# A change to a kernel

A Trainium2 kernel in raw Bass. Each change is traced through the code before it is run; then its result is given, and at the end why.

## The inputs

From the reference program:

~~~python
kernel_name = 'mk_audio_tower_d1_tok_audfeat256_r4_729b77'
~~~

The reference program's inputs, by name, type and shape:

~~~text
x: float32 [64, 250, 64]
L0_tok_w_real: float32 [64, 64, 16]
L0_tok_w_imag: float32 [64, 64, 16]
L0_tok_phases: float32 [16]
L0_attn_ln_w: float32 [2, 64]
L0_attn_ln_b: float32 [2, 64]
L0_attn_in_w: float32 [2, 64, 256]
L0_attn_in_b: float32 [2, 256]
L0_attn_conv_w: float32 [2, 4, 128]
L0_attn_conv_b: float32 [2, 128]
L0_attn_xproj_w: float32 [2, 128, 144]
L0_attn_dtproj_w: float32 [2, 16, 128]
L0_attn_dtproj_b: float32 [2, 128]
L0_attn_A_log: float32 [2, 128, 64]
L0_attn_D_param: float32 [2, 128]
L0_attn_out_w: float32 [2, 128, 64]
L0_attn_out_b: float32 [2, 64]
L0_ffn_gate_w: float32 [64, 8]
L0_ffn_gate_b: float32 [8]
L0_ffn_W1: float32 [8, 64, 128]
L0_ffn_b1: float32 [8, 128]
L0_ffn_W2: float32 [8, 128, 64]
L0_ffn_b2: float32 [8, 64]
~~~

## The kernel

This version passes the check below. Parts that the changes do not touch are left out, as marked.

~~~python
from contextlib import ExitStack
import concourse.bass as bass
from concourse import mybir
ALU = mybir.AluOpType
ACT = mybir.ActivationFunctionType
AX = mybir.AxisListType
F32 = mybir.dt.float32
F32R = mybir.dt.float32r
EPS = 1e-5
PI = 3.14159265358979
ROUND = 12582912.0
TWO_PI_HI = 6.28125
# ... lines 13 to 15 left out
def audio_tower(nc, x, w_real, w_imag, phases, ln_w, ln_b, in_w, in_b, conv_w, conv_b, xproj_w,
                dtproj_w, dtproj_b, D_param, out_w, out_b, gate_w, gate_b, W1, b1, W2, b2, out):
    B, S, CIN = x.shape
    COUT, _, K = w_real.shape
    SO = S - K + 1
    NL, D, DI2 = in_w.shape
    DI = DI2 // 2
    DS = (xproj_w.shape[2] - dtproj_w.shape[1]) // 2
    RK = dtproj_w.shape[1]
    E, _, H = W1.shape
    G = 4
    NCH = B // G
    UI = S // 2
    U = (SO + 1) // 2
    JT = K // 2 + 1
# ... lines 31 to 36 stand in the diff
    with ExitStack() as ctx:
        def sb(name, shape, dt=F32):
            return ctx.enter_context(nc.sbuf_tensor(name, shape, dt))
        def sem(name):
            return ctx.enter_context(nc.semaphore(name))
        bank = [ctx.enter_context(nc.psum_tensor(f"bank{i}", [128, 512], F32)) for i in range(8)]
        HEAD = bank[0]
        RING = [[bank[1], bank[2]], [bank[3], bank[4]]]
        HID = [bank[5], bank[6]]
        YB = bank[7]
        ident = sb("ident", [128, 128])
# ... lines 48 to 52 left out
        b1c = vcol[:, 6 * NL:6 * NL + E]
# ... lines 54 to 66 left out
        inh = sb("inh", [128, NL, DI2], F32R)
        inl = sb("inl", [128, NL, DI2], F32R)
# ... lines 69 to 76 left out
        owd = sb("owd", [DI, NL, D])
        obr = sb("obr", [U, NL, D])
# ... lines 79 to 82 left out
        rank = sb("rank", [U, E])
        w1f = sb("w1f", [128, E, H])
# ... lines 85 to 91 stand in the diff
        r1m = sb("r1m", [U, NB])
        xs = sb("xs", [UI, G, 128])
# ... lines 94 to 96 left out
        ct = sb("ct", [U, TD])
# ... lines 98 to 110 left out
        base = sb("base", [U, 2, TD])
        base_t = sb("base_t", [U, 2, TD])
        at = [sb(f"at{i}", [128, 2 * HALF], F32R) for i in range(3)]
# ... lines 114 to 136 left out
        lsel = sb("lsel", [U, NB, E])
        lsh = sb("lsh", [U, NB, E])
        lex = sb("lex", [U, NB, E])
# ... lines 140 to 147 stand in the diff
        s_w = sem("weights_in")
        s_id = sem("ident_ready")
        s_pz = sem("pool_consts")
# ... lines 151 to 161 left out
        weights_ready = sem("weights_ready")
        s_x = sem("x_in")
        s_out = sem("out_stored")
        xt_ready = sem("xt_ready")
        xh_ready = sem("xh_ready")
        xl_ready = sem("xl_ready")
        conv_done = sem("conv_done")
        cf_ready = sem("cf_ready")
        t1_done = sem("t1_done")
        c_saved = sem("c_saved")
        ln_sum = [sem(f"ln_sum{i}") for i in range(3)]
        ln_d = [sem(f"ln_d{i}") for i in range(3)]
        ln_sq = [sem(f"ln_sq{i}") for i in range(3)]
        ln_ve = [sem(f"ln_ve{i}") for i in range(3)]
        ln_var = [sem(f"ln_var{i}") for i in range(3)]
        ln_small = [sem(f"ln_small{i}") for i in range(3)]
        ln_a = [sem(f"ln_a{i}") for i in range(3)]
        ln_hi = [sem(f"ln_hi{i}") for i in range(3)]
        ln_lo = [sem(f"ln_lo{i}") for i in range(3)]
        base_part = [sem(f"base_part{i}") for i in range(2)]
        base_ready = [sem(f"base_ready{i}") for i in range(2)]
        t2_done = [sem(f"t2_done{i}") for i in range(3)]
        at_a = [sem(f"at_a{i}") for i in range(3)]
        at_b = [sem(f"at_b{i}") for i in range(3)]
        in_done = [sem(f"in_done{i}") for i in range(2)]
        xc_ready = [sem(f"xc_ready{i}") for i in range(2)]
        sg_ready = [sem(f"sg_ready{i}") for i in range(2)]
        u0_ready = [sem(f"u0_ready{i}") for i in range(2)]
        bc_done = [sem(f"bc_done{i}") for i in range(2)]
        bm_ready = [sem(f"bm_ready{i}") for i in range(2)]
        bcp_ready = [sem(f"bcp_ready{i}") for i in range(2)]
        bc_ready = [sem(f"bc_ready{i}") for i in range(2)]
        dt_done = [sem(f"dt_done{i}") for i in range(2)]
# ... lines 195 to 197 left out
        dt_ready = [sem(f"dt_ready{i}") for i in range(2)]
        u1_ready = [sem(f"u1_ready{i}") for i in range(2)]
        o0_done = [sem(f"o0_done{i}") for i in range(2)]
        o1_done = [sem(f"o1_done{i}") for i in range(2)]
        zy_ready = [sem(f"zy_ready{i}") for i in range(2)]
        zb_ready = [sem(f"zb_ready{i}") for i in range(2)]
        z_ready = [sem(f"z_ready{i}") for i in range(2)]
        gate_done = sem("gate_done")
        lgt_ready = sem("lgt_ready")
        lsh_ready = sem("lsh_ready")
        lex_ready = sem("lex_ready")
        gate_step = sem("gate_step")
        cw_ready = sem("cw_ready")
        cwT_done = sem("cwT_done")
        cwT_ready = sem("cwT_ready")
        b2_done = sem("b2_done")
        acc_init = sem("acc_init")
        hid_done = sem("hid_done")
        gelu_done = sem("gelu_done")
# ... lines 217 to 222 stand in the diff
            (vrow[2 * NL:3 * NL, :], conv_w[:, conv_w.shape[1] - 1, :]),
            (vrow[3 * NL:4 * NL, :], conv_b),
            (vrow[4 * NL:5 * NL, :], dtproj_b),
            (vrow[5 * NL:6 * NL, :], D_param),
            (vrow[6 * NL:6 * NL + E, :], b1),
            (wr_s[:, :], w_real.rearrange("o i k -> o (i k)")),
            (wi_s[:, :], w_imag.rearrange("o i k -> o (i k)")),
            (ph[:, 0, :], phases.rearrange("(a k) -> a k", a=1).broadcast_to([COUT, K])),
# ... lines 231 to 239 left out
        for h in range(2):
            weight_loads.append((vrow[6 * NL + E:7 * NL + E, h * D:(h + 1) * D], ln_w))
            weight_loads.append((vrow[7 * NL + E:8 * NL + E, h * D:(h + 1) * D], ln_b))
            weight_loads.append((inw[h * D:(h + 1) * D, :, :], in_w.rearrange("l d n -> d l n")))
            weight_loads.append((gwf[h * D:(h + 1) * D, :], gate_w))
            weight_loads.append((w1f[h * D:(h + 1) * D, :, :], W1.rearrange("e d h -> d e h")))
        NW = 16 * (len(weight_loads) + NB)
        @block.sync
        def _(sp):
            for dst, src in weight_loads:
# ... lines 250 to 258 stand in the diff
                sp.dma_start(out_pairs[:, bass.ds(c * G, G), :],
# ... lines 260 to 274 stand in the diff
            for e in range(E):
                pool.memset(rank[:, e:e + 1], float(E - e)).then_inc(s_pz, 1)
            pool.memset(ident[:, :], 0.0).then_inc(s_id, 1)
# ... lines 278 to 284 stand in the diff
            def td(a):
                return a.rearrange("u (n d) -> u n d", d=D)
# ... lines 287 to 293 stand in the diff
                pool.wait_ge(ln_small[i], c * n + 1)
                pool.tensor_tensor(r1q[:, :], lnr[:, i, :], lnr[:, i, :], ALU.mult).then_inc(ln_small[i], 1)
                pool.wait_ge(ln_small[i], c * n + 2)
                pool.tensor_tensor(r1v[:, :], r1q[:, :], lnvar[:, i, :], ALU.mult).then_inc(ln_small[i], 1)
                pool.wait_ge(ln_small[i], c * n + 3)
                pool.tensor_tensor(r1m[:, :], r1v[:, :], inv_d[:, :], ALU.mult).then_inc(ln_small[i], 1)
                pool.wait_ge(ln_small[i], c * n + 4)
                pool.tensor_tensor(r1w[:, :], r1m[:, :], eps[:, :], ALU.add).then_inc(ln_small[i], 1)
                pool.wait_ge(ln_small[i], c * n + 5)
                pool.tensor_tensor(r2[:, :], r1w[:, :], nhalf[:, :], ALU.pow).then_inc(ln_small[i], 1)
                pool.wait_ge(ln_small[i], c * n + 6)
# ... lines 305 to 382 stand in the diff
                                   bias=bias_g[:, l:l + 1]).then_inc(sg_ready[l], 1)
# ... lines 384 to 434 stand in the diff
            def link(ins):
                steps[0] += 1
                ins.then_inc(v_w, 1)
                dve.wait_ge(v_w, steps[0])
            dve.wait_ge(s_w, NW)
# ... lines 440 to 486 left out
            dve.nop().then_inc(weights_ready, 1)
            def td(a):
                return a.rearrange("u (n d) -> u n d", d=D)
            def bcast(a, w=D):
# ... lines 491 to 530 stand in the diff
                ln_center(i, c, src)
                ln_variance(i, c)
                ln_scale(i, c)
                ln_split(i, c)
# ... lines 535 to 563 stand in the diff
                    cols = slice(h * HALF, (h + 1) * HALF)
                    dve.wait_ge(ex_ready[l], 2 * c + h + 1)
                    dve.tensor_scalar(ex[l][:, cols], ex[l][:, cols], SOFTPLUS_CAP, None, ALU.min)\
                        .then_inc(exc_ready[l], 1)
            def steps_of_time(l, c):
# ... lines 569 to 575 stand in the diff
                    dve.wait_ge(u0_ready[l], 2 * c + h + 1)
                    dve.tensor_tensor(dt[l][:, cols], dt[l][:, cols], u0[l][:, cols], ALU.mult)\
                        .then_inc(u1_ready[l], 1)
# ... lines 579 to 585 stand in the diff
                dve.tensor_tensor(td(zy[l][:, :]), td(RING[l][1][0:U, :]), bcast(bc[l][:, :]), ALU.mult)\
# ... lines 587 to 597 stand in the diff
                at_step = [0]
                def link(ins):
# ... lines 600 to 604 left out
                ranks = rank[:, :].rearrange("u (a e) -> u a e", a=1).broadcast_to([U, NB, E])
                dve.wait_ge(gate_done, c + 1)
# ... lines 607 to 613 stand in the diff
                link(dve.reduce_max(lkx[:, :], lcd[:, :, :], AX.X))
                link(dve.tensor_tensor(lhot[:, :, :], lcd[:, :, :], spread(lkx), ALU.is_equal))
                link(dve.scalar_tensor_tensor(lg2[:, :, :], lhot[:, :, :], LOGIT_DROP, lgt[:, :, :], ALU.mult, ALU.add))
                link(dve.reduce_max(lmx2[:, :], lg2[:, :, :], AX.X))
                link(dve.tensor_tensor(leq2[:, :, :], lg2[:, :, :], spread(lmx2), ALU.is_equal))
                link(dve.tensor_tensor(lcd2[:, :, :], leq2[:, :, :], ranks, ALU.mult))
                link(dve.reduce_max(lkx2[:, :], lcd2[:, :, :], AX.X))
                link(dve.tensor_tensor(lhot2[:, :, :], lcd2[:, :, :], spread(lkx2), ALU.is_equal))
                dve.tensor_tensor(lsel[:, :, :], lhot[:, :, :], lhot2[:, :, :], ALU.add)
                dve.wait_ge(lex_ready, c + 1)
                link(dve.reduce_sum(lsm[:, :], lex[:, :, :], AX.X))
# ... lines 625 to 661 stand in the diff
            pe.wait_ge(s_w, NW)
            pe.transpose(bank[6][:, 0:NV], vrow[:, :], ident[0:NV, 0:NV]).then_inc(vcol_done, 1)
            pe.wait_ge(vcol_ready, 1)
            for l in range(NL):
                for h in range(2):
                    mm = pe.matmul(bank[3][:, 2 * l + h:2 * l + h + 1], inw[0:D, l, h * DI:(h + 1) * DI],
                                   lnb[0:D, l:l + 1], start=True, stop=True)
            mm.then_inc(inbias_done, 1)
            for l in range(NL):
                mm = pe.transpose(bank[4][0:RK, l * DI:(l + 1) * DI], xpw[:, l, 0:RK], ident[:, :])
            mm.then_inc(xpT_done, 1)
            pe.wait_ge(xpT_ready, 1)
            for l in range(NL):
                mm = pe.matmul(bank[5][:, l * DI:(l + 1) * DI], xpT[:, l, :], dpw[:, l, :], start=True, stop=True)
            mm.then_inc(wdt_done, 1)
            pe.wait_ge(wk_ready, 1)
            for j in range(JT):
                for p in range(2):
                    mm = pe.transpose(bank[j // 4][:, (j % 4) * 128 + p * COUT:(j % 4) * 128 + (p + 1) * COUT],
                                      wk[:, 2 * j + 1 - p:2 * j + 3 - p, :].rearrange("o k i -> o (k i)"),
                                      ident[0:COUT, 0:COUT])
            mm.then_inc(cwp_done, 1)
            pe.wait_ge(weights_ready, 1)
            def cols(n):
# ... lines 686 to 692 stand in the diff
            def conv(c):
                pe.wait_ge(xl_ready, c + 1)
                n = 0
                for w, v in ((cwh, xh), (cwh, xl), (cwl, xh)):
                    for j in range(JT):
                        mm = pe.matmul(HEAD[:, 0:G * U], w[:, j, :], v[:, :, j:j + U],
                                       start=(n == 0), stop=(n == 3 * JT - 1))
                        n += 1
                mm.then_inc(conv_done, 1)
            def transpose_c(c):
                pe.wait_ge(cf_ready, c + 1)
                for g in range(G):
                    mm = pe.transpose(HEAD[0:U, g * 128:(g + 1) * 128], cf[:, g, :], ident[:, :])
                mm.then_inc(t1_done, 1)
            def transpose_rows(i, c, to):
# ... lines 708 to 730 stand in the diff
                    pe.wait_ge(sg_ready[l], 2 * c + h + 1)
                    for n in range(G):
                        mm = pe.matmul(RING[l][h][0:U, n * 128:(n + 1) * 128], xc[l][:, cols(h * G + n)],
                                       xpw[:, l, RK:RK + 2 * DS], start=True, stop=True)
                    mm.then_inc(bc_done[l], 1)
            def project_dt(l, c):
                for h in range(2):
# ... lines 738 to 750 stand in the diff
                                   start=True, stop=True)
                mm.then_inc(o1_done[l], 1)
# ... lines 753 to 769 stand in the diff
            def hidden(e, c):
                for h in range(2):
                    if e:
                        pe.wait_ge(gelu_done, 2 * E * c + 2 * e + h - 1)
                    for k, w in enumerate((w1h, w1l)):
                        mm = pe.matmul(HID[h][:, 0:HALF], w[:, e, :], at[2][:, h * HALF:(h + 1) * HALF],
                                       start=(k == 0), stop=(k == 1))
                    mm.then_inc(hid_done, 1)
            def expert_out(e, c):
                if e:
                    pe.wait_ge(py_ready, E * c + e)
                else:
                    pe.wait_ge(acc_init, c + 1)
                pe.wait_ge(gelu_done, 2 * E * c + 2 * e + 2)
                for n in range(NB):
# ... lines 785 to 808 stand in the diff
        'L0_ffn_gate_b', 'L0_ffn_W1', 'L0_ffn_b1', 'L0_ffn_W2', 'L0_ffn_b2']
# ... lines 810 to 828 left out
~~~

## The check

Each version is built for the chip and then run in the instruction-level simulator with its race detector on. The run must end, and the outputs must be finite and agree with the reference within bounds. A version can fail by a data race, a semaphore race, a deadlock, NaN or inf, wrong values, a read of memory that it has not written, or a refusal by the build. The simulator fills memory that was never written with NaN and refuses most reads of bytes that still belong to an earlier tile.

## Change 1, to the kernel above

~~~diff
--- before.py
+++ after.py
@@ -31,6 +31,7 @@
     NB = 2 * G
     HALF = NB // 2 * U
     TD = NB * D
+    EP = 128 // NB
     xv = x.rearrange("b (v c) i -> v b (c i)", c=2)
     out_pairs = out[:, 0:2 * (U - 1), :].rearrange("b (u c) d -> u b (c d)", c=2)
     out_last = out[:, 2 * (U - 1):SO, :].rearrange("b c d -> c b d")
@@ -85,7 +86,7 @@
         w1h = sb("w1h", [128, E, H], F32R)
         w1l = sb("w1l", [128, E, H], F32R)
         w2s = sb("w2s", [H, E, D])
-        b2d = sb("b2d", [NB * E, NB, D])
+        b2d = sb("b2d", [128, NB, D])
         nhalf = sb("nhalf", [U, NB])
         inv_d = sb("inv_d", [U, NB])
         eps = sb("eps", [U, NB])
@@ -140,8 +141,8 @@
         lsm = sb("lsm", [U, NB])
         lrc = sb("lrc", [U, NB])
         lpw = sb("lpw", [U, NB, E])
-        cwt = sb("cwt", [U, NB, E])
-        cwT = sb("cwT", [NB * E, U])
+        cwt = sb("cwt", [U, NB, EP])
+        cwT = sb("cwT", [128, U])
         gl = [sb(f"gl{i}", [H, 2 * HALF]) for i in range(2)]
         py = [sb(f"py{i}", [U, TD]) for i in range(2)]
         acc = sb("acc", [U, TD])
@@ -217,6 +218,16 @@
         y_done = sem("y_done")
         py_ready = sem("py_ready")
         acc_add = sem("acc_add")
+        def reuse(eng, last, n):
+            if not isinstance(n, int) or n > 0:
+                eng.wait_ge(last, n)
+        def run_steps(eng, step, peeled=0):
+            for t in range(4):
+                step(t, *(t - k if t >= k else None for k in (1, 2, 3)))
+            with eng.Fori(1, NCH - 3 - peeled) as i:
+                step(i + 3, i + 2, i + 1, i)
+            for t in range(NCH - peeled, NCH + 3):
+                step(*(t - k if t - k < NCH else None for k in range(4)))
         block = ctx.enter_context(nc.Block())
         weight_loads = [
             (vrow[0:2 * NL, :], in_b.rearrange("l (h d) -> (l h) d", h=2)),
@@ -250,9 +261,9 @@
                 sp.dma_start(dst, src).then_inc(s_w, 16)
             sp.wait_ge(s_pz, 1)
             for n in range(NB):
-                sp.dma_start(b2d[n * E:(n + 1) * E, n, :], b2).then_inc(s_w, 16)
+                sp.dma_start(b2d[n * EP:n * EP + E, n, :], b2).then_inc(s_w, 16)
             def load(c):
-                sp.wait_ge(xt_ready, c)
+                reuse(sp, xt_ready, c)
                 sp.dma_start(xs[:, :, :], xv[:, bass.ds(c * G, G), :]).then_inc(s_x, 16)
             def store(c):
                 sp.wait_ge(acc_add, (c + 1) * E)
@@ -260,15 +271,18 @@
                              acc[0:U - 1, :].rearrange("u (g n) -> u g n", g=G)).then_inc(s_out, 16)
                 sp.dma_start(out_last[:, bass.ds(c * G, G), :],
                              acc[U - 1:U, :].rearrange("u (g n) -> u g n", g=G)[:, :, 0:D]).then_inc(s_out, 16)
+            def step(h, a, b, f):
+                if h is not None and not (isinstance(h, int) and h == NCH - 1):
+                    load(h + 1)
+                if f is not None:
+                    store(f)
             load(0)
-            with sp.Fori(0, NCH - 1) as c:
-                load(c + 1)
-                store(c)
-            store(NCH - 1)
+            run_steps(sp, step, peeled=1)
             sp.wait_ge(s_out, 32 * NCH)
         @block.gpsimd
         def _(pool):
             pool.memset(b2d[:, :, :], 0.0).then_inc(s_pz, 1)
+            pool.memset(cwt[:, :, :], 0.0).then_inc(s_pz, 1)
             pool.memset(nhalf[:, :], -0.5).then_inc(s_pz, 1)
             pool.memset(inv_d[:, :], 1.0 / D).then_inc(s_pz, 1)
             pool.memset(eps[:, :], EPS).then_inc(s_pz, 1)
@@ -278,7 +292,7 @@
             pool.wait_ge(s_id, 1)
             pool.affine_select(out=ident[:, :], in_=ident[:, :], compare_op=ALU.not_equal, fill=1.0,
                                base=0, pattern=[[-1, 128]], channel_multiplier=1).then_inc(s_id, 1)
-            pool.wait_ge(s_pz, 4 + E)
+            pool.wait_ge(s_pz, 5 + E)
             pool.wait_ge(s_w, NW)
             def bcast(a):
                 return a.rearrange("u (n a) -> u n a", a=1).broadcast_to([U, NB, D])
@@ -287,7 +301,7 @@
             def ln_rows(i, c):
                 n = 1 if i else 7
                 pool.wait_ge(ln_ve[i], c + 1)
-                pool.wait_ge(ln_a[i], c)
+                reuse(pool, ln_a[i], c)
                 pool.tensor_tensor(lnr[:, i, :], lnve[:, i, :], nhalf[:, :], ALU.pow).then_inc(ln_small[i], 1)
                 if i:
                     return
@@ -305,78 +319,98 @@
                 pool.tensor_tensor(r12[:, :], r2[:, :], lnr[:, i, :], ALU.mult).then_inc(ln_small[i], 1)
             def ln_split(i, c):
                 pool.wait_ge(ln_small[i], (c + 1) * (1 if i else 7))
-                pool.wait_ge(t2_done[i], 2 * c)
-                pool.wait_ge(ln_lo[i], c)
+                reuse(pool, t2_done[i], 2 * c)
+                reuse(pool, ln_lo[i], c)
                 pool.tensor_tensor(lhl[:, i, :, 0:D].bitcast(F32R), td(lnd[:, i, :]),
                                    bcast(lnr[:, i, :] if i else r12[:, :]), ALU.mult).then_inc(ln_hi[i], 1)
             def base0(c):
-                pool.wait_ge(zy_ready[0], c)
-                pool.wait_ge(z_ready[0], c)
+                pool.wait_ge(ln_small[0], c * 7 + 1)
+                reuse(pool, base_ready[0], c)
                 pool.tensor_tensor(td(base_t[:, 0, :]), td(lnd[:, 0, :]), bcast(lnr[:, 0, :]), ALU.mult)\
                     .then_inc(base_part[0], 1)
                 pool.wait_ge(base_part[0], c + 1)
+                reuse(pool, zb_ready[0], c)
                 pool.tensor_tensor(td(base[:, 0, :]), td(base_t[:, 0, :]),
                                    obr[:, 0:1, :].broadcast_to([U, NB, D]), ALU.add).then_inc(base_ready[0], 1)
+            def base1_part(c):
+                pool.wait_ge(c_saved, c + 1)
+                reuse(pool, base_ready[1], c)
+                pool.tensor_tensor(td(base_t[:, 1, :]), td(ct[:, :]), obr[:, 1:2, :].broadcast_to([U, NB, D]),
+                                   ALU.add).then_inc(base_part[1], 1)
             def base1(c):
+                pool.wait_ge(base_part[1], c + 1)
                 pool.wait_ge(z_ready[0], c + 1)
-                pool.wait_ge(z_ready[1], c)
-                pool.tensor_tensor(base_t[:, 1, :], z[0][:, :], ct[:, :], ALU.add).then_inc(base_part[1], 1)
-                pool.wait_ge(base_part[1], c + 1)
-                pool.tensor_tensor(td(base[:, 1, :]), td(base_t[:, 1, :]),
-                                   obr[:, 1:2, :].broadcast_to([U, NB, D]), ALU.add).then_inc(base_ready[1], 1)
-            def experts(c):
-                for e in range(E):
-                    pool.wait_ge(py_ready, c * E + e + 1)
-                    if e == 0:
-                        pool.wait_ge(acc_init, c + 1)
-                    pool.wait_ge(acc_add, c * E + e)
-                    pool.tensor_tensor(acc[:, :], acc[:, :], py[e % 2][:, :], ALU.add).then_inc(acc_add, 1)
-            with pool.Fori(0, NCH) as c:
-                ln_rows(0, c)
-                base0(c)
-                ln_split(0, c)
-                ln_rows(1, c)
-                ln_split(1, c)
-                base1(c)
-                ln_rows(2, c)
-                ln_split(2, c)
-                experts(c)
+                reuse(pool, zb_ready[1], c)
+                pool.tensor_tensor(base[:, 1, :], base_t[:, 1, :], z[0][:, :], ALU.add).then_inc(base_ready[1], 1)
+            def add_expert(e, c):
+                pool.wait_ge(py_ready, c * E + e + 1)
+                if e == 0:
+                    pool.wait_ge(acc_init, c + 1)
+                reuse(pool, acc_add, c * E + e)
+                pool.tensor_tensor(acc[:, :], acc[:, :], py[e % 2][:, :], ALU.add).then_inc(acc_add, 1)
+            def step(h, a, b, f):
+                if a is not None:
+                    base1_part(a)
+                if a is not None:
+                    ln_rows(1, a)
+                    ln_split(1, a)
+                if f is not None:
+                    add_expert(0, f)
+                    add_expert(1, f)
+                if h is not None:
+                    ln_rows(0, h)
+                    ln_split(0, h)
+                if f is not None:
+                    add_expert(2, f)
+                    add_expert(3, f)
+                if b is not None:
+                    ln_rows(2, b)
+                    ln_split(2, b)
+                if f is not None:
+                    for e in range(4, E):
+                        add_expert(e, f)
+                if h is not None:
+                    base0(h)
+                if a is not None:
+                    base1(a)
+            run_steps(pool, step)
         @block.scalar
         def _(act):
             act.wait_ge(angles_ready, 1)
             act.activation(cs[:, :, :], phk[:, :, :], ACT.Sin).then_inc(sin_ready, 1)
             def head_hi(c):
                 act.wait_ge(xt_ready, c + 1)
-                act.wait_ge(conv_done, c)
+                reuse(act, conv_done, c)
                 act.copy(xh[:, :, 0:UI], HEAD[:, 0:G * UI].rearrange("p (g v) -> p g v", g=G))\
                     .then_inc(xh_ready, 1)
             def head_conv(c):
                 act.wait_ge(conv_done, c + 1)
-                act.wait_ge(t1_done, c)
+                reuse(act, t1_done, c)
                 act.copy(cf[:, :, :], HEAD[:, 0:G * U].rearrange("p (g u) -> p g u", g=G)).then_inc(cf_ready, 1)
             def head_tok(c):
                 act.wait_ge(t1_done, c + 1)
-                act.wait_ge(base_part[1], c)
+                reuse(act, base_part[1], c)
                 act.copy(ct[:, :], HEAD[0:U, :]).then_inc(c_saved, 1)
             def ln_square(i, c):
                 act.wait_ge(ln_d[i], c + 1)
-                act.wait_ge(ln_var[i], c)
+                reuse(act, ln_var[i], c)
                 act.activation(lnsq[:, i, :], lnd[:, i, :], ACT.Square).then_inc(ln_sq[i], 1)
             def at_second(i, c, src):
                 act.wait_ge(t2_done[i], 2 * c + 2)
                 if i < 2:
-                    act.wait_ge(in_done[i], 4 * c)
+                    reuse(act, in_done[i], 4 * c)
                 else:
-                    act.wait_ge(hid_done, 2 * E * c)
-                    act.wait_ge(gate_done, c)
+                    reuse(act, hid_done, 2 * E * c)
+                    reuse(act, gate_done, c)
                 act.copy(at[i][:, HALF:2 * HALF], src[:, 0:HALF]).then_inc(at_b[i], 1)
-            def silus(l, c):
+            def silu_x(l, c):
                 for h in range(2):
                     act.wait_ge(in_done[l], 4 * c + h + 1)
-                    act.wait_ge(dt_done[l], 2 * c)
-                    act.wait_ge(u0_ready[l], 2 * c)
+                    reuse(act, o0_done[l], c)
+                    reuse(act, u0_ready[l], 2 * c)
                     act.activation(xc[l][:, h * HALF:(h + 1) * HALF], RING[l][h][:, 0:HALF], ACT.Silu,
                                    bias=bias_x[:, l:l + 1], scale=tapw[:, l:l + 1]).then_inc(xc_ready[l], 1)
+            def silu_gate(l, c):
                 for h in range(2):
                     act.wait_ge(in_done[l], 4 * c + h + 3)
                     act.activation(sg[l][:, h * HALF:(h + 1) * HALF], RING[l][h][:, 0:HALF], ACT.Silu,
@@ -384,51 +418,86 @@
             def states(l, c):
                 for h in range(2):
                     act.wait_ge(bc_done[l], 2 * c + h + 1)
-                    act.wait_ge(bcp_ready[l], 2 * c)
+                    reuse(act, bcp_ready[l], 2 * c)
                     act.copy(bm[l][:, h * G:(h + 1) * G, :],
                              RING[l][h][0:U, :].rearrange("u (n s) -> u n s", n=G)[:, :, 0:DS])\
                         .then_inc(bm_ready[l], 1)
-            def softplus(l, c):
+            def softplus_exp(l, c):
                 for h in range(2):
                     act.wait_ge(dt_done[l], 2 * c + h + 1)
-                    act.wait_ge(dt_ready[l], 2 * c)
+                    reuse(act, dt_ready[l], 2 * c)
                     act.activation(ex[l][:, h * HALF:(h + 1) * HALF], RING[l][h][:, 0:HALF], ACT.Exp,
                                    bias=dpb[:, l:l + 1]).then_inc(ex_ready[l], 1)
+            def softplus_ln(l, c):
                 for h in range(2):
                     act.wait_ge(exc_ready[l], 2 * c + h + 1)
                     act.activation(ex[l][:, h * HALF:(h + 1) * HALF], ex[l][:, h * HALF:(h + 1) * HALF],
                                    ACT.Ln, bias=1.0).then_inc(lg_ready[l], 1)
             def gate_exp(c):
                 act.wait_ge(lsh_ready, c + 1)
-                act.wait_ge(cw_ready, c)
+                reuse(act, cw_ready, c)
                 act.activation(lex[:, :, :], lsh[:, :, :], ACT.Exp).then_inc(lex_ready, 1)
-            def gelus(c):
-                for e in range(E):
-                    for h in range(2):
-                        act.wait_ge(hid_done, 2 * E * c + 2 * e + h + 1)
-                        if e >= 2:
-                            act.wait_ge(y_done, E * c + e - 1)
-                        else:
-                            act.wait_ge(y_done, E * c)
-                        act.activation(gl[e % 2][:, h * HALF:(h + 1) * HALF], HID[h][:, 0:HALF], ACT.Gelu,
-                                       bias=b1c[:, e:e + 1]).then_inc(gelu_done, 1)
+            def gelu(e, c):
+                for h in range(2):
+                    act.wait_ge(hid_done, 2 * E * c + 2 * e + h + 1)
+                    if e >= 2:
+                        act.wait_ge(y_done, E * c + e - 1)
+                    else:
+                        reuse(act, y_done, E * c)
+                    act.activation(gl[e % 2][:, h * HALF:(h + 1) * HALF], HID[h][:, 0:HALF], ACT.Gelu,
+                                   bias=b1c[:, e:e + 1]).then_inc(gelu_done, 1)
+            def step(h, a, b, f):
+                if a is not None:
+                    at_second(0, a, RING[0][1])
+                if b is not None:
+                    at_second(1, b, RING[1][1])
+                if a is not None:
+                    silu_x(0, a)
+                if b is not None:
+                    silu_x(1, b)
+                if f is not None:
+                    at_second(2, f, HID[1])
+                if a is not None:
+                    silu_gate(0, a)
+                if b is not None:
+                    silu_gate(1, b)
+                act.preload_act_table_set("natural_log_exp_and_others")
+                if f is not None:
+                    gate_exp(f)
+                if a is not None:
+                    states(0, a)
+                if b is not None:
+                    states(1, b)
+                if h is not None:
+                    head_hi(h)
+                if a is not None:
+                    softplus_exp(0, a)
+                if b is not None:
+                    softplus_exp(1, b)
+                if a is not None:
+                    softplus_ln(0, a)
+                if b is not None:
+                    softplus_ln(1, b)
+                if h is not None:
+                    head_conv(h)
+                    head_tok(h)
+                if f is not None:
+                    gelu(0, f)
+                if a is not None:
+                    ln_square(1, a)
+                if f is not None:
+                    gelu(1, f)
+                if h is not None:
+                    ln_square(0, h)
+                if f is not None:
+                    gelu(2, f)
+                if b is not None:
+                    ln_square(2, b)
+                if f is not None:
+                    for e in range(3, E):
+                        gelu(e, f)
             act.wait_ge(weights_ready, 1)
-            with act.Fori(0, NCH) as c:
-                head_hi(c)
-                head_conv(c)
-                head_tok(c)
-                ln_square(0, c)
-                for l in range(NL):
-                    if l:
-                        ln_square(1, c)
-                    at_second(l, c, RING[l][1])
-                    silus(l, c)
-                    states(l, c)
-                    softplus(l, c)
-                ln_square(2, c)
-                at_second(2, c, HID[1])
-                gate_exp(c)
-                gelus(c)
+            run_steps(act, step)
         @block.vector
         def _(dve):
             steps = [0]
@@ -491,40 +560,40 @@
                 return a.rearrange("u (n a) -> u n a", a=1).broadcast_to([U, NB, w])
             def head_lo(c):
                 dve.wait_ge(xh_ready, c + 1)
-                dve.wait_ge(conv_done, c)
+                reuse(dve, conv_done, c)
                 dve.tensor_tensor(xl[:, :, 0:UI], HEAD[:, 0:G * UI].rearrange("p (g v) -> p g v", g=G),
                                   xh[:, :, 0:UI].bitcast(F32), ALU.subtract).then_inc(xl_ready, 1)
             def ln_center(i, c, src):
                 if i == 0:
                     dve.wait_ge(c_saved, c + 1)
-                    dve.wait_ge(base_part[0], c)
+                    reuse(dve, base_part[0], c)
                 else:
                     dve.wait_ge(z_ready[i - 1], c + 1)
-                dve.wait_ge(ln_d[i], c)
+                reuse(dve, ln_d[i], c)
                 dve.reduce_sum(lnsum[:, i, :], td(src[:, :]), AX.X).then_inc(ln_sum[i], 1)
                 dve.wait_ge(ln_sum[i], c + 1)
-                dve.wait_ge(ln_sq[i], c)
-                dve.wait_ge(ln_a[i], c)
-                dve.wait_ge(ln_hi[i], c)
+                reuse(dve, ln_sq[i], c)
+                reuse(dve, ln_a[i], c)
+                reuse(dve, ln_hi[i], c)
                 dve.scalar_tensor_tensor(td(lnd[:, i, :]), bcast(lnsum[:, i, :]), -1.0 / D, td(src[:, :]),
                                          ALU.mult, ALU.add).then_inc(ln_d[i], 1)
             def ln_variance(i, c):
                 dve.wait_ge(ln_sq[i], c + 1)
-                dve.wait_ge(ln_small[i], c * (1 if i else 7))
-                dve.wait_ge(ln_ve[i], c)
+                reuse(dve, ln_small[i], c * (1 if i else 7))
+                reuse(dve, ln_ve[i], c)
                 dve.reduce_sum(lnvar[:, i, :], td(lnsq[:, i, :]), AX.X).then_inc(ln_var[i], 1)
                 dve.wait_ge(ln_var[i], c + 1)
                 dve.tensor_scalar(lnve[:, i, :], lnvar[:, i, :], 1.0 / D, EPS, ALU.mult, ALU.add)\
                     .then_inc(ln_ve[i], 1)
             def ln_scale(i, c):
                 dve.wait_ge(ln_small[i], (c + 1) * (1 if i else 7))
-                dve.wait_ge(ln_lo[i], c)
+                reuse(dve, ln_lo[i], c)
                 dve.tensor_tensor(td(lna[:, i, :]), td(lnd[:, i, :]), bcast(lnr[:, i, :] if i else r12[:, :]),
                                   ALU.mult).then_inc(ln_a[i], 1)
             def ln_split(i, c):
                 dve.wait_ge(ln_hi[i], c + 1)
                 dve.wait_ge(ln_a[i], c + 1)
-                dve.wait_ge(t2_done[i], 2 * c)
+                reuse(dve, t2_done[i], 2 * c)
                 dve.tensor_tensor(lhl[:, i, :, D:2 * D], td(lna[:, i, :]), lhl[:, i, :, 0:D],
                                   ALU.subtract).then_inc(ln_lo[i], 1)
             def layernorm(i, c, src):
@@ -535,29 +604,29 @@
             def at_first(i, c, src):
                 dve.wait_ge(t2_done[i], 2 * c + 1)
                 if i < 2:
-                    dve.wait_ge(in_done[i], 4 * c)
+                    reuse(dve, in_done[i], 4 * c)
                 else:
-                    dve.wait_ge(hid_done, 2 * E * c)
-                    dve.wait_ge(gate_done, c)
+                    reuse(dve, hid_done, 2 * E * c)
+                    reuse(dve, gate_done, c)
                 dve.tensor_copy(at[i][:, 0:HALF], src[:, 0:HALF]).then_inc(at_a[i], 1)
             def gated(l, c):
                 for h in range(2):
                     cols = slice(h * HALF, (h + 1) * HALF)
                     dve.wait_ge(xc_ready[l], 2 * c + h + 1)
                     dve.wait_ge(sg_ready[l], 2 * c + h + 1)
-                    dve.wait_ge(o0_done[l], c)
-                    dve.wait_ge(u1_ready[l], 2 * c)
+                    reuse(dve, o0_done[l], c)
+                    reuse(dve, u1_ready[l], 2 * c)
                     dve.tensor_tensor(u0[l][:, cols], xc[l][:, cols], sg[l][:, cols], ALU.mult)\
                         .then_inc(u0_ready[l], 1)
             def states(l, c):
                 for h in range(2):
                     dve.wait_ge(bm_ready[l], 2 * c + h + 1)
-                    dve.wait_ge(bc_ready[l], c)
+                    reuse(dve, bc_ready[l], c)
                     dve.tensor_tensor(bcp[l][:, h * G:(h + 1) * G, :],
                                       RING[l][h][0:U, :].rearrange("u (n s) -> u n s", n=G)[:, :, DS:2 * DS],
                                       bm[l][:, h * G:(h + 1) * G, :], ALU.mult).then_inc(bcp_ready[l], 1)
                 dve.wait_ge(bcp_ready[l], 2 * c + 2)
-                dve.wait_ge(zy_ready[l], c)
+                reuse(dve, zy_ready[l], c)
                 dve.reduce_sum(bc[l][:, :], bcp[l][:, :, :], AX.X).then_inc(bc_ready[l], 1)
             def clamp(l, c):
                 for h in range(2):
@@ -569,7 +638,7 @@
                 for h in range(2):
                     cols = slice(h * HALF, (h + 1) * HALF)
                     dve.wait_ge(lg_ready[l], 2 * c + h + 1)
-                    dve.wait_ge(o1_done[l], c)
+                    reuse(dve, o1_done[l], c)
                     dve.scalar_tensor_tensor(dt[l][:, cols], RING[l][h][:, 0:HALF], dpb[:, l:l + 1], ex[l][:, cols],
                                              ALU.add, ALU.max).then_inc(dt_ready[l], 1)
                     dve.wait_ge(dt_ready[l], 2 * c + h + 1)
@@ -579,7 +648,7 @@
             def layer_out(l, c):
                 dve.wait_ge(o0_done[l], c + 1)
                 dve.wait_ge(base_ready[l], c + 1)
-                dve.wait_ge(z_ready[l], c)
+                reuse(dve, z_ready[l], c)
                 dve.tensor_tensor(zb[l][:, :], RING[l][0][0:U, :], base[:, l, :], ALU.add).then_inc(zb_ready[l], 1)
                 dve.wait_ge(o1_done[l], c + 1)
                 dve.wait_ge(bc_ready[l], c + 1)
@@ -587,11 +656,11 @@
                     .then_inc(zy_ready[l], 1)
                 dve.wait_ge(zb_ready[l], c + 1)
                 dve.wait_ge(zy_ready[l], c + 1)
-                dve.wait_ge(ln_d[l + 1], c)
+                reuse(dve, ln_d[l + 1], c)
                 if l == 0:
-                    dve.wait_ge(base_part[1], c)
+                    reuse(dve, base_part[1], c)
                 else:
-                    dve.wait_ge(acc_init, c)
+                    reuse(dve, acc_init, c)
                 dve.tensor_tensor(z[l][:, :], zy[l][:, :], zb[l][:, :], ALU.add).then_inc(z_ready[l], 1)
             NGS = 15
             def gate(c):
@@ -607,7 +676,7 @@
                 link(dve.tensor_tensor(lgt[:, :, :], YB[0:U, 0:NB * E].rearrange("u (n e) -> u n e", e=E),
                                        gbr[:, :].rearrange("u (a e) -> u a e", a=1).broadcast_to([U, NB, E]), ALU.add))
                 link(dve.reduce_max(lmx[:, :], lgt[:, :, :], AX.X))
-                dve.wait_ge(lex_ready, c)
+                reuse(dve, lex_ready, c)
                 dve.tensor_tensor(lsh[:, :, :], lgt[:, :, :], spread(lmx), ALU.subtract).then_inc(lsh_ready, 1)
                 link(dve.tensor_tensor(leq[:, :, :], lgt[:, :, :], spread(lmx), ALU.is_equal))
                 link(dve.tensor_tensor(lcd[:, :, :], leq[:, :, :], ranks, ALU.mult))
@@ -625,37 +694,97 @@
                 link(dve.reciprocal(lrc[:, :], lsm[:, :]))
                 link(dve.tensor_tensor(lpw[:, :, :], lex[:, :, :], spread(lrc), ALU.mult))
                 assert at_step[0] == NGS
-                dve.wait_ge(py_ready, E * c)
-                dve.tensor_tensor(cwt[:, :, :], lpw[:, :, :], lsel[:, :, :], ALU.mult).then_inc(cw_ready, 1)
+                reuse(dve, py_ready, E * c)
+                dve.tensor_tensor(cwt[:, :, 0:E], lpw[:, :, :], lsel[:, :, :], ALU.mult).then_inc(cw_ready, 1)
+            def expert_base(c):
                 dve.wait_ge(cwT_done, c + 1)
-                dve.wait_ge(b2_done, c)
-                dve.tensor_copy(cwT[:, :], YB[0:NB * E, 0:U]).then_inc(cwT_ready, 1)
+                reuse(dve, b2_done, c)
+                dve.tensor_copy(cwT[:, :], YB[:, 0:U]).then_inc(cwT_ready, 1)
+            def acc_start(c):
                 dve.wait_ge(b2_done, c + 1)
-                dve.wait_ge(s_out, 32 * c)
+                reuse(dve, s_out, 32 * c)
                 dve.tensor_tensor(acc[:, :], YB[0:U, :], z[1][:, :], ALU.add).then_inc(acc_init, 1)
-            def experts(c):
-                for e in range(E):
-                    dve.wait_ge(y_done, c * E + e + 1)
-                    if e >= 2:
-                        dve.wait_ge(acc_add, c * E + e - 1)
-                    else:
-                        dve.wait_ge(acc_add, c * E)
-                    dve.tensor_tensor(td(py[e % 2][:, :]), td(YB[0:U, :]),
-                                      cwt[:, :, e:e + 1].broadcast_to([U, NB, D]), ALU.mult).then_inc(py_ready, 1)
-            with dve.Fori(0, NCH) as c:
-                head_lo(c)
-                for l in range(NL):
-                    layernorm(l, c, z[0] if l else ct)
-                    at_first(l, c, RING[l][0])
-                    gated(l, c)
-                    states(l, c)
-                    clamp(l, c)
-                    steps_of_time(l, c)
-                    layer_out(l, c)
-                layernorm(2, c, z[1])
-                at_first(2, c, HID[0])
-                gate(c)
-                experts(c)
+            def product(e, c):
+                dve.wait_ge(y_done, c * E + e + 1)
+                if e >= 2:
+                    dve.wait_ge(acc_add, c * E + e - 1)
+                else:
+                    reuse(dve, acc_add, c * E)
+                dve.tensor_tensor(td(py[e % 2][:, :]), td(YB[0:U, :]),
+                                  cwt[:, :, e:e + 1].broadcast_to([U, NB, D]), ALU.mult).then_inc(py_ready, 1)
+            def step(h, a, b, f):
+                if a is not None:
+                    at_first(0, a, RING[0][0])
+                if b is not None:
+                    at_first(1, b, RING[1][0])
+                if f is not None:
+                    at_first(2, f, HID[0])
+                if a is not None:
+                    gated(0, a)
+                if f is not None:
+                    gate(f)
+                if b is not None:
+                    gated(1, b)
+                if a is not None:
+                    states(0, a)
+                if b is not None:
+                    states(1, b)
+                if h is not None:
+                    head_lo(h)
+                if f is not None:
+                    expert_base(f)
+                if a is not None:
+                    clamp(0, a)
+                if b is not None:
+                    clamp(1, b)
+                if a is not None:
+                    steps_of_time(0, a)
+                if b is not None:
+                    steps_of_time(1, b)
+                if f is not None:
+                    acc_start(f)
+                if a is not None:
+                    layer_out(0, a)
+                    ln_center(1, a, z[0])
+                if b is not None:
+                    layer_out(1, b)
+                if f is not None:
+                    product(0, f)
+                if h is not None:
+                    ln_center(0, h, ct)
+                if a is not None:
+                    ln_variance(1, a)
+                if f is not None:
+                    product(1, f)
+                if b is not None:
+                    ln_center(2, b, z[1])
+                if h is not None:
+                    ln_variance(0, h)
+                if f is not None:
+                    product(2, f)
+                if a is not None:
+                    ln_scale(1, a)
+                    ln_split(1, a)
+                if f is not None:
+                    product(3, f)
+                if b is not None:
+                    ln_variance(2, b)
+                if h is not None:
+                    ln_scale(0, h)
+                if f is not None:
+                    product(4, f)
+                if h is not None:
+                    ln_split(0, h)
+                if b is not None:
+                    ln_scale(2, b)
+                if f is not None:
+                    product(5, f)
+                if b is not None:
+                    ln_split(2, b)
+                if f is not None:
+                    product(6, f)
+                    product(7, f)
+            run_steps(dve, step)
         @block.tensor
         def _(pe):
             pe.wait_ge(s_id, 2)
@@ -686,7 +815,7 @@
                 return slice(n * U, (n + 1) * U)
             def transpose_x(c):
                 pe.wait_ge(s_x, 16 * (c + 1))
-                pe.wait_ge(c_saved, c)
+                reuse(pe, c_saved, c)
                 for g in range(G):
                     mm = pe.transpose(HEAD[:, g * UI:(g + 1) * UI], xs[:, g, :], ident[0:UI, 0:UI])
                 mm.then_inc(xt_ready, 1)
@@ -708,23 +837,22 @@
                 pe.wait_ge(ln_lo[i], c + 1)
                 for h in range(2):
                     if i < 2:
-                        pe.wait_ge([zb_ready, zy_ready][h][i], c)
+                        reuse(pe, [zb_ready, zy_ready][h][i], c)
                     else:
-                        pe.wait_ge(gelu_done, 2 * E * c)
+                        reuse(pe, gelu_done, 2 * E * c)
                     for n in range(G):
                         mm = pe.transpose(to[h][:, cols(n)], lhl[:, i, h * G + n, :], ident[0:U, 0:U])
                     mm.then_inc(t2_done[i], 1)
-            def project_in(l, c):
-                for m in range(2):
-                    for h in range(2):
-                        if m:
-                            pe.wait_ge(xc_ready[l], 2 * c + h + 1)
-                        else:
-                            pe.wait_ge([at_a, at_b][h][l], c + 1)
-                        for n, w in enumerate((inh, inl)):
-                            mm = pe.matmul(RING[l][h][:, 0:HALF], w[:, l, m * DI:(m + 1) * DI],
-                                           at[l][:, h * HALF:(h + 1) * HALF], start=(n == 0), stop=(n == 1))
-                        mm.then_inc(in_done[l], 1)
+            def project_in(l, m, c):
+                for h in range(2):
+                    if m:
+                        pe.wait_ge(xc_ready[l], 2 * c + h + 1)
+                    else:
+                        pe.wait_ge([at_a, at_b][h][l], c + 1)
+                    for n, w in enumerate((inh, inl)):
+                        mm = pe.matmul(RING[l][h][:, 0:HALF], w[:, l, m * DI:(m + 1) * DI],
+                                       at[l][:, h * HALF:(h + 1) * HALF], start=(n == 0), stop=(n == 1))
+                    mm.then_inc(in_done[l], 1)
             def project_states(l, c):
                 pe.wait_ge(xc_ready[l], 2 * c + 2)
                 for h in range(2):
@@ -738,13 +866,14 @@
                     pe.wait_ge(bcp_ready[l], 2 * c + h + 1)
                     pe.matmul(RING[l][h][:, 0:HALF], wdt[:, l, :], xc[l][:, h * HALF:(h + 1) * HALF],
                               start=True, stop=True).then_inc(dt_done[l], 1)
-            def project_out(l, c):
+            def project_out0(l, c):
                 pe.wait_ge(dt_ready[l], 2 * c + 1)
                 pe.wait_ge(u0_ready[l], 2 * c + 2)
                 for n in range(NB):
                     mm = pe.matmul(RING[l][0][0:U, n * D:(n + 1) * D], u0[l][:, cols(n)], owd[:, l, :],
                                    start=True, stop=True)
                 mm.then_inc(o0_done[l], 1)
+            def project_out1(l, c):
                 pe.wait_ge(u1_ready[l], 2 * c + 2)
                 for n in range(NB):
                     mm = pe.matmul(RING[l][1][0:U, n * D:(n + 1) * D], dt[l][:, cols(n)], ow[:, l, :],
@@ -753,17 +882,17 @@
             def gate(c):
                 pe.wait_ge(at_a[2], c + 1)
                 pe.wait_ge(at_b[2], c + 1)
-                pe.wait_ge(py_ready, E * c)
+                reuse(pe, py_ready, E * c)
                 for n in range(NB):
                     for k, w in enumerate((gwh, gwl)):
                         mm = pe.matmul(YB[0:U, n * E:(n + 1) * E], at[2][:, cols(n)], w[:, :],
                                        start=(k == 0), stop=(k == 1))
                 mm.then_inc(gate_done, 1)
+            def expert_weights(c):
+                pe.wait_ge(cw_ready, c + 1)
+                pe.transpose(YB[:, 0:U], cwt[:, :, :].rearrange("u n e -> u (n e)"), ident[0:U, 0:U])\
+                    .then_inc(cwT_done, 1)
             def expert_bias(c):
-                pe.wait_ge(weights_ready, 1)
-                pe.wait_ge(cw_ready, c + 1)
-                pe.transpose(YB[0:NB * E, 0:U], cwt[:, :, :].rearrange("u n e -> u (n e)"), ident[0:U, 0:U])\
-                    .then_inc(cwT_done, 1)
                 pe.wait_ge(cwT_ready, c + 1)
                 pe.matmul(YB[0:U, :], cwT[:, :], b2d[:, :, :].rearrange("k n d -> k (n d)"),
                           start=True, stop=True).then_inc(b2_done, 1)
@@ -785,24 +914,56 @@
                     mm = pe.matmul(YB[0:U, n * D:(n + 1) * D], gl[e % 2][:, cols(n)], w2s[:, e, :],
                                    start=True, stop=True)
                 mm.then_inc(y_done, 1)
-            with pe.Fori(0, NCH) as c:
-                transpose_x(c)
-                conv(c)
-                transpose_c(c)
-                for l in range(NL):
-                    transpose_rows(l, c, RING[l])
-                    project_in(l, c)
-                    project_states(l, c)
-                    project_dt(l, c)
-                    project_out(l, c)
-                transpose_rows(2, c, HID)
-                gate(c)
-                hidden(0, c)
-                expert_bias(c)
-                for e in range(E):
-                    if e + 1 < E:
-                        hidden(e + 1, c)
-                    expert_out(e, c)
+            def step(h, a, b, f):
+                if a is not None:
+                    transpose_rows(0, a, RING[0])
+                if b is not None:
+                    transpose_rows(1, b, RING[1])
+                if a is not None:
+                    project_in(0, 0, a)
+                if b is not None:
+                    project_in(1, 0, b)
+                if f is not None:
+                    transpose_rows(2, f, HID)
+                if a is not None:
+                    project_in(0, 1, a)
+                if b is not None:
+                    project_in(1, 1, b)
+                if f is not None:
+                    gate(f)
+                if a is not None:
+                    project_states(0, a)
+                if b is not None:
+                    project_states(1, b)
+                if h is not None:
+                    transpose_x(h)
+                if a is not None:
+                    project_dt(0, a)
+                if b is not None:
+                    project_dt(1, b)
+                if f is not None:
+                    expert_weights(f)
+                if h is not None:
+                    conv(h)
+                if f is not None:
+                    expert_bias(f)
+                    hidden(0, f)
+                if h is not None:
+                    transpose_c(h)
+                if a is not None:
+                    project_out0(0, a)
+                if b is not None:
+                    project_out0(1, b)
+                if a is not None:
+                    project_out1(0, a)
+                if b is not None:
+                    project_out1(1, b)
+                if f is not None:
+                    for e in range(E):
+                        if e + 1 < E:
+                            hidden(e + 1, f)
+                        expert_out(e, f)
+            run_steps(pe, step)
 _INS = ['x', 'L0_tok_w_real', 'L0_tok_w_imag', 'L0_tok_phases', 'L0_attn_ln_w', 'L0_attn_ln_b', 'L0_attn_in_w',
         'L0_attn_in_b', 'L0_attn_conv_w', 'L0_attn_conv_b', 'L0_attn_xproj_w', 'L0_attn_dtproj_w',
         'L0_attn_dtproj_b', 'L0_attn_D_param', 'L0_attn_out_w', 'L0_attn_out_b', 'L0_ffn_gate_w',
~~~

### Trace

1. Hunks in order.
- Adds `EP = 128 // NB`; widens `b2d`, `cwt` and `cwT` to 128 rows or `NB*EP` columns.
- Adds `reuse` (skips a wait of 0) and `run_steps`, a four-stage skew: head `h=t`, layer 0 `a=t-1`, layer 1 `b=t-2`, experts `f=t-3`.
- SP: bias loads move to rows `n*EP`; `load(h+1)` and `store(f)` are put in `step`, with one peeled step.
- Pool: new memset of `cwt` on `s_pz`; `base0` changes waits; `base1` is split into `base1_part` (`ct` + `obr`) and `base1` (+ `z[0]`); experts are interleaved.
- Act: `silus` and `softplus` split, a table preload, skewed order.
- DVE: `reuse` waits, `gate` split into `expert_base` and `acc_start`, skewed order.
- PE: `project_in`, `project_out` and `expert_bias` split, skewed order.

2. `run_steps` trips. t=0 is (0,None,None,None); t=3 is (3,2,1,0). The loop's first trip, i=1, is (4,3,2,1), and its last, i=NCH-4, is t=NCH-1. The tail covers NCH to NCH+2, ending with f=NCH-1. With `peeled=1` the loop stops at t=NCH-2, and t=NCH-1 is a Python int, so `h == NCH - 1` suppresses the load. Each chunk is visited once when NCH is at least 4; the value of NCH is not printed.

3. Padded experts. G=4 gives NB=8 and EP=16, so `cwt` flattens to 128 columns and the transpose fills `YB[:, 0:U]`. Are the pads written? `pool.memset(cwt[:, :, :], 0.0)` writes them, and `b2d` is zeroed before its DMAs. Memsets number b2d, cwt, nhalf, inv_d, eps plus E ranks, matching `5 + E`. Pool's later `ln_small` increments, on which DVE waits, follow that wait, so the memset precedes the `cwt` write and PE's read through `cw_ready`. Closed.

4. `ct` now has readers in two stages. `head_tok(c)` waits `base_part[1]` >= c, which is `base1_part(c-1)`. Does `ln_center(0,c-1)` still finish first? Act issued `ln_square(0,c-1)` in the previous step, which waits `ln_d[0]` >= c, the increment of the last `ct` read. Closed.

5. `base`, `base_t` and `lnd`. `base0(c)` waits `base_ready[0]` >= c (the old reader of `base_t[0]`) and `zb_ready[0]` >= c (the old reader of `base[0]`). `base1_part(c)` waits `base_ready[1]` >= c, and `base1` waits `zb_ready[1]` >= c. `lnd[0]` is rewritten after `base_part[0]`, `ln_sq`, `ln_a` and `ln_hi`. All covered.

6. `z[0]` and its Pool reader. The read was the instruction incrementing `base_part[1]`. Now it is `pool.tensor_tensor(base[:, 1, :], base_t[:, 1, :], z[0][:, :], ALU.add).then_inc(base_ready[1], 1)`. The writer still carries `if l == 0: reuse(dve, base_part[1], c)`. Question: what holds the `z[0]` write of chunk c behind the Pool read of chunk c-1?

With c=1: DVE writes `z[0]` in step t=2. It waits `base_part[1]` >= 1, met by `base1_part(0)`, which reads `ct` and never touches `z[0]`. It also waits `ln_d[1]` >= 1, which is DVE's own reading. Pool reads `z[0]` of chunk 0 in `base1(0)`, the last instruction of Pool's step t=1, setting `base_ready[1]` to 1.

7. A transitive path could still order them.
- `layer_out(0,1)` waits `base_ready[0]` >= 2. That is `base0(1)`, in Pool step 1, issued just before `base1(0)`. It shows nothing about the later instruction.
- `base_ready[1]` >= 1 is awaited by DVE only in `layer_out(1,0)`, in step 2 after `layer_out(0,1)`.
- Pool's `base1_part(1)` also awaits it and sets `base_part[1]` to 2. That value is awaited by `head_tok(2)`, `base1(1)` and `layer_out(0,2)`. `head_tok(2)` sets `c_saved` to 3, which DVE awaits in `ln_center(0,2)`, after `layer_out(0,1)`.
- PE's `project_out0/1(0,1)` follow `transpose_c(2)`, which needs `cf_ready` 3 from `head_conv(2)`; Act issues that before `head_tok(2)`. So `o0_done` and `o1_done` do not carry it.
- Pool's next work after `base1_part(1)` is `ln_rows(1,1)`, which needs `ln_ve[1]` >= 2, itself after the `z[0]` write.

At a middle chunk c=6 the thresholds shift alike: the write in t=7 waits `base_part[1]` >= 6, while the read is signalled by `base_ready[1]` reaching 6. Expert adds do not help: in Pool step 6 all of them precede `base1(5)`, and in DVE step 7 every product follows `layer_out(0,6)`. No path is found. The Trainium skill's overview says the engines run in parallel and synchronise only through semaphores, so a long time gap is no order.

8. `z[1]`: `acc_start(c-1)` and `layer_out(1,c)` share a DVE step in that order, and the `acc_init` wait covers the read. Closed.

9. `xc` reuse: `silu_x` waits `o0_done` >= c. `project_out0` issues after all reads of `xc` on PE, and the Trainium skill's TensorE page states that MATMULs complete in program order. Closed. `HEAD` is guarded by `c_saved`, the ring banks by `zb_ready` and `zy_ready`, and YB by `py_ready`, `cw_ready`, `cwT_ready` and `acc_init`.

10. Cycles. SP issues `load(t+1)` before `store(t-3)`, so PE's next head is fed. `product(4)` needs three adds; Pool's third follows `ln_split(0,h)`, whose inputs come from `ln_variance(0,h)` before `product(2)`. `ln_variance(2)` needs `ln_square(2)`, after `gelu(2)`, which needs only `y_done` of expert 0. No cycle appears.

11. Weighing: the buffers other than `z[0]` have an ordering line. The `z[0]` overwrite is left with a wait on a semaphore whose meaning moved: `base_part[1]` no longer reports the read. Timing would usually place the Pool read well before the write, so values would probably survive, but no semaphore chain orders the pair from the second chunk on. A race detector that goes by ordering should report DVE's write of `z[0]` against Pool's read. The forecast is a data race.

Verdict before the run: it fails with a data race (chance of passing: 12 in 100).

### Result

The version failed with a data race.

~~~text
RaceCondition: Single-core race (core 0)
WRITE(z0) without proper synchronization with prior op READ(z0) which is Pool instruction #44, but this WRITE is only synchronized with Pool instructions through #43.
Prior Instruction I-222 :  PL TensorTensor wait:S[z_ready0]>=1 out=[dt.float32@base_set+512:[[1024, 118], [1, 512]]] in=[dt.float32@base_t_set+512:[[1024, 118], [1, 512]], dt.float32@z0_set:[[512, 118], [1, 512]]] op=AluOpType.add  update:S[base_ready1]++1
Current Instruction I-1563 : DVE TensorTensor wait:S[base_part1]>=1 out=[dt.float32@z0_set:[[512, 118], [1, 512]]] in=[dt.float32@zy0_set:[[512, 118], [1, 512]], dt.float32@zb0_set:[[512, 118], [1, 512]]] op=AluOpType.add  update:S[z_ready0]++1
~~~

## Trying a fix

Step 6 found it: I-1563, DVE's write of z0, waits only S[base_part1]>=1, while I-222, Pool instruction #44, reads z0 and reports by S[base_ready1]++1. The write must wait for base_ready[1] >= c; the other printed waits on base_part[1] still match its readers.

~~~diff
--- before.py
+++ after.py
@@ -659,5 +659,5 @@
                 reuse(dve, ln_d[l + 1], c)
                 if l == 0:
-                    reuse(dve, base_part[1], c)
+                    reuse(dve, base_ready[1], c)
                 else:
                     reuse(dve, acc_init, c)
~~~

The z[0] write of chunk c now waits for the increment of base1(c-1), the Pool read itself. That read sits in Pool step c and needs only z_ready[0] and zb_ready[1] values set by DVE in step c, while the write is in step c+1, so no cycle arises. Pool's own waits order successive base_ready[1] increments. The remaining risk is a second fault hidden behind the first, in the long skewed schedule or the loop tail. Chance of passing: 87 in 100.

The patched version passed the check.

The run confirms that the moved wait clears the race and that the schedule ends with accepted values; the patched version was not run on a chip. It cures the fault and gives up only the unsafe overlap. The cause's "waits only" fits the printed instruction; `layer_out` also waits on other semaphores, `ln_d[1]` among them. The forecast's "needs only" is false: `base1` also waits for `base_part[1]`, behind earlier Pool work.

## Why change 1 failed

A wait on a semaphore orders work only against the increments that it counts and what is ordered before them. This rests on the Trainium skill's overview: engines run in parallel and synchronise only through semaphores. Before the change, `base1` read `z[0]` in the very instruction that incremented `base_part[1]`. A chip has the same missing order, so a late Pool read could take the new chunk's `z[0]`.

The trace in hindsight. The forecast was right, by the real cause. Step 6 decided it and step 7, which ruled out the transitive paths, holds.

Two claims are false, though the forecast does not rest on them. Step 2 says that each chunk is visited once when `NCH` is at least 4, but SP runs with `peeled=1` and needs more. At 4, `range(4)` and `range(NCH - peeled, NCH + 3)` both give t=3, whose step holds `store(0)`. Step 10 says that `gelu(2)` "needs only `y_done` of expert 0"; it also waits on `hid_done`, which `hidden(2, f)` supplies after `expert_out(0, f)`, so `acc_init` is needed too. That adds no cycle: DVE issues `acc_start(f)` before `ln_variance(2, b)`.

Step 4's closing chain holds: `ln_square(0,c-1)` waits `ln_d[0]` >= c, and Act issues it before `head_tok(c)`. The race stopped the first run before it could settle step 10's deadlock search, but the patched version runs to the end with the same issue order.

To carry over. When one instruction is split or its operands regrouped across two, check every wait on its old semaphore: each must still count the instruction that now reads the buffer about to be overwritten, unless another chain of waits already orders that read before the overwrite.
